# A change to a kernel

A Trainium2 kernel in raw Bass. Each change is traced through the code before it is run; then its result is given, and at the end why.

## The inputs

The reference program's inputs, by name, type and shape:

~~~text
x: float32 [32, 32, 128]
ctx_1024: float32 [32, 257, 128]
mask_BxSxS2_ik0: int32 [32, 32, 257]
mask_Bx1x1xS2_ik0: int32 [32, 1, 1, 257]
L0_xattn_Wq: float32 [128, 128]
L0_xattn_bq: float32 [128]
L0_xattn_Wk: float32 [128, 128]
L0_xattn_bk: float32 [128]
L0_xattn_Wv: float32 [128, 128]
L0_xattn_bv: float32 [128]
L0_xattn_Wo: float32 [128, 128]
L0_xattn_bo: float32 [128]
L0_attn_w_qkv: float32 [128, 384]
L0_attn_b_qkv: float32 [384]
L0_attn_w_proj: float32 [128, 128]
L0_attn_b_proj: float32 [128]
L0_ffn_ln_g: float32 [128]
L0_ffn_ln_b: float32 [128]
L0_ffn_abel_w: float32 [128, 128]
L0_ffn_abel_b: float32 [128]
L0_ffn_gate_w_moe: float32 [128, 8]
L0_ffn_gate_b_moe: float32 [8]
L0_ffn_w1: float32 [8, 128, 512]
L0_ffn_b1: float32 [8, 512]
L0_ffn_w2: float32 [8, 512, 128]
L0_ffn_b2: float32 [8, 128]
L0_ffn_gens: float32 [3, 128, 128]
L0_ffn_mix_w: float32 [256, 1]
L0_ffn_mix_b: float32 [1]
L1_xattn_Wq: float32 [128, 128]
L1_xattn_bq: float32 [128]
L1_xattn_Wk: float32 [128, 128]
L1_xattn_bk: float32 [128]
L1_xattn_Wv: float32 [128, 128]
L1_xattn_bv: float32 [128]
L1_xattn_Wo: float32 [128, 128]
L1_xattn_bo: float32 [128]
L1_attn_qK: float32 [128, 128]
L1_attn_qV: float32 [128, 128]
L1_attn_kK: float32 [128, 128]
L1_attn_kV: float32 [128, 128]
L1_attn_vK: float32 [128, 128]
L1_attn_vV: float32 [128, 128]
L1_attn_pK: float32 [128, 128]
L1_attn_pV: float32 [128, 128]
L1_attn_fK: float32 [512, 128]
L1_attn_fV: float32 [512, 128]
L1_ffn_router_w: float32 [8, 128]
L1_ffn_router_b: float32 [8]
L1_ffn_W: float32 [8, 128, 256]
L1_ffn_V: float32 [8, 128, 256]
L1_ffn_W_out: float32 [8, 256, 128]
~~~

## The kernel

This version passes the check below. Parts that the changes do not touch are left out, as marked.

~~~python
import concourse.bass as bass
from concourse import mybir
from contextlib import ExitStack
NB, NQ, NK, D = 32, 32, 257, 128
TOKENS = NB * NQ
P = 128
TILES = TOKENS // P
BPT = P // NQ
GROUPS = 2
TPG = TILES // GROUPS
GW = TPG * P
H, HD = 16, D // 16
HG = 4
HPG = H // HG
KC = NK // P
LAST = KC * P
NE, DF, DH = 8, 4 * D, 256
# ... lines 18 to 21 left out
def perceiver(nc, io, out_d):
    fp32, fp32r, i32, u32 = mybir.dt.float32, mybir.dt.float32r, mybir.dt.int32, mybir.dt.uint32
    ALU, ACT, AX = mybir.AluOpType, mybir.ActivationFunctionType, mybir.AxisListType.X
    ctx = ExitStack()
    with ctx:
        def sb(name, shape, dt=fp32):
            return ctx.enter_context(nc.sbuf_tensor(name, shape, dt))
        sems = {}
# ... lines 30 to 46 stand in the diff
            "x": {st: GROUPS for st in "cdef"}, "x_res": {st: GROUPS for st in "df"},
            "wT_p": {"m": 1, "b": 1, "d": 1, "f": 2, "g": 1}, "wT": {"m": 1, "b": 1, "d": 1, "f": 2, "g": 1},
# ... lines 49 to 52 left out
        in_stages.update({f"{w}_loaded{slot}": {"d": 16 * NE // 2, "g": n * 16 * NE // 2} for w, n in (("w1", 2), ("w2", 1)) for slot in range(2)})
# ... lines 54 to 56 left out
        def sem(name):
            name = stage_of(name)[1]
            if name not in sems:
                sems[name] = ctx.enter_context(nc.semaphore(name))
            return sems[name]
        def nth(name, n):
            stage, rest = stage_of(name)
            if stage is not None:
                stages = list(in_stages[rest])
                n = n + sum(in_stages[rest][st] for st in stages[:stages.index(stage)])
            return sem(name), n
# ... lines 68 to 70 left out
        hT = sb("hT", [P, TOKENS])
        qT = sb("qT", [P, TOKENS])
        kT = sb("kT", [P, TOKENS])
        oT = sb("oT", [P, TOKENS])
        aT = sb("aT", [P, TOKENS])
        r1 = sb("r1", [P, NB * KC * D])
        ctxT = sb("ctxT", [P, NB, NK])
# ... lines 78 to 80 left out
        r6 = sb("r6", [P, 4096])
        ctx_last = sb("ctx_last", [NB, D])
        ident = sb("ident", [P, P])
# ... lines 84 to 89 stand in the diff
        last_mask = sb("last_mask", [P, TILES, NB])
        stats = sb("stats", [P, TILES, 6])
# ... lines 92 to 102 left out
        cols = sb("cols", [P, 16])
# ... lines 104 to 137 left out
        top_f = sb("top_f", [P, TILES, 2])
# ... lines 139 to 145 stand in the diff
        e_group = sb("e_group", [4 * HG, HG])
        e_last_in = sb("e_last_in", [P, 2, BPT * HG])
# ... lines 148 to 155 stand in the diff
        f_nmax = sb("f_nmax", [P, 5, TILES])
        f_sum = sb("f_sum", [P, 5, TILES])
# ... lines 158 to 160 left out
        bank = [ctx.enter_context(nc.psum_tensor(f"bank{i}", [P, 512], fp32)) for i in range(8)]
        ctx_keys = r1[:, :].rearrange("p (b c d) -> p b c d", b=NB, c=KC)
        BQ0, BV0, BQ, BK, BV, BK0, LN_G, LN_B, BQ1, BK1, BV1 = range(11)
        def group_bank(g, k):
            return bank[4 * g + k]
        def gx(t, g):
            return t[:, g * TPG:(g + 1) * TPG, :] if len(t.shape) == 3 else t[:, g * GW:(g + 1) * GW]
# ... lines 168 to 191 left out
        def link(eng, key, ins):
            eng.wait_ge(sem("step_" + key), mark(key, ins))
# ... lines 194 to 201 left out
        def probsT(g):
            return r6[:, g * 2048:(g + 1) * 2048].rearrange("p (j a n) -> p j a n", j=TPG, a=HG)
        def b_probs(t):
            return r3[:, t * NK:(t + 1) * NK]
        def b_probsT(t):
            return r6[:, 1536 + t * LAST:1536 + (t + 1) * LAST]
        b_last = r6[:, 0:TILES * NB].rearrange("p (t b) -> p t b", t=TILES)
        b_lastT = r6[0:NB, 512:512 + TILES * P].rearrange("p (t n) -> p t n", t=TILES)
# ... lines 210 to 217 stand in the diff
                   for b in range(BPT)]
        e_v = ring(kT, 0, LAST).rearrange("p b (c d) -> p b c d", c=KC)
# ... lines 220 to 226 stand in the diff
        f_v = r1[:, F0 + 12 * D:F0 + 16 * D].rearrange("p (i d) -> p i d", i=4)
        G0 = F0 + 16 * D
        before = r1[:, G0:G0 + P]
        router_rows = r1[0:NE, G0 + P:G0 + P + D]
        picked, picked_before, kept = (r1[:, G0 + P + D + i * TILES * NE:G0 + P + D + (i + 1) * TILES * NE].rearrange("p (t e) -> p t e", t=TILES)
# ... lines 232 to 261 left out
        def _(sp):
# ... lines 263 to 267 left out
            for c, name in ((BQ0, "L0_xattn_bq"), (BV0, "L0_xattn_bv"), (BK0, "L0_xattn_bk")):
                sp.dma_start(cols[:, c:c + 1], io[name].rearrange("(p a) -> p a", a=1)).then_inc(sem("b_w_loaded"), 16)
            sp.dma_start(bo_row[:, :], io["L0_xattn_bo"].rearrange("(a n) -> a n", a=1).broadcast_to([P, D])).then_inc(sem("b_w_loaded"), 16)
# ... lines 271 to 278 left out
            for i, c in enumerate((BQ, BK, BV)):
                sp.dma_start(cols[:, c:c + 1], io["L0_attn_b_qkv"][i * D:(i + 1) * D].rearrange("(p a) -> p a", a=1)).then_inc(sem("c_w_loaded"), 16)
            sp.dma_start(bproj_row[:, :], io["L0_attn_b_proj"].rearrange("(a n) -> a n", a=1).broadcast_to([P, D])).then_inc(sem("c_w_loaded"), 16)
# ... lines 282 to 291 left out
            ):
                sp.dma_start(dst, src).then_inc(sem("d_w_loaded"), 16)
            for i, name in enumerate(("Wq", "Wk", "Wv", "Wo")):
                sp.dma_start(w_e[:, i, :], io["L1_xattn_" + name]).then_inc(sem("e_w_loaded"), 16)
            for c, name in ((BQ1, "bq"), (BK1, "bk"), (BV1, "bv")):
                sp.dma_start(cols[:, c:c + 1], io["L1_xattn_" + name].rearrange("(p a) -> p a", a=1)).then_inc(sem("e_w_loaded"), 16)
            sp.dma_start(bo1_row[:, :], io["L1_xattn_bo"].rearrange("(a n) -> a n", a=1).broadcast_to([P, D])).then_inc(sem("e_w_loaded"), 16)
            for i, name in enumerate(("qK", "kK", "vK")):
                sp.dma_start(w_b[:, i, :], io["L1_attn_" + name]).then_inc(sem("f_w_loaded"), 16)
            sp.dma_start(router_row[:, :], io["L1_ffn_router_b"].rearrange("(a n) -> a n", a=1).broadcast_to([P, NE])).then_inc(sem("g_w_loaded"), 16)
# ... lines 302 to 351 left out
        def pool_rstd(gp, ph, g, n):
            gp.wait_ge(*nth(ph + "_var", g + 1))
            sl = slice(g * TPG, (g + 1) * TPG)
# ... lines 355 to 369 left out
        def act_v_in(a_, ph, g, src, ready):
            a_.wait_ge(*nth(ready, g + 1))
# ... lines 372 to 376 left out
        def pool_inv_tok(gp, ph, g):
            gp.wait_ge(*nth(ph + "_inv", g + 1))
            for j in range(TPG):
                dst = h[:, g * TPG + j, :].rearrange("p (a h d) -> p a h d", a=HG, h=HPG)
                i = nc.gpsimd.tensor_copy(dst, head_inv[:, g, :, j * HPG:(j + 1) * HPG].unsqueeze(3).broadcast_to([P, HG, HPG, HD]))
            i.then_inc(sem(ph + "_inv_tok"), 1)
        def pool_split_w1(gp, ph, e, slot):
# ... lines 384 to 390 left out
            nc.gpsimd.tensor_tensor(low.bitcast(fp32r), w, high, ALU.subtract).then_inc(sem(ph + "_w1_split"), 1)
# ... lines 392 to 396 left out
        def _(gp):
# ... lines 398 to 439 left out
            for g in range(GROUPS):
                gp.wait_ge(*nth("d_h", g + 1))
                nc.gpsimd.tensor_tensor(gx(x, g), gx(x, g), gx(res, g), ALU.add).then_inc(sem("d_x_res"), 1)
            for g in range(GROUPS):
                gp.wait_ge(*nth("d_x_res", g + 1))
                gp.wait_ge(sem("d_abel"), g + 1)
                nc.gpsimd.tensor_tensor(gx(x, g), gx(x, g), gx(abel, g), ALU.add).then_inc(sem("d_x_abel"), 1)
            pool_split_other_w1(gp, "d")
            def prepare_keys(t, slot, b):
                if not first_batches(t):
# ... lines 450 to 464 stand in the diff
                                        ones[:, 0:HG], ALU.mult).then_inc(sem("e_p_last"), 1)
                gp.wait_ge(sem("e_inv"), BPT * t + (b + 1))
                nc.gpsimd.tensor_tensor(e_inv_tok[:, b % 2, :].rearrange("p (g f) -> p g f", g=HG),
                                        e_inv[:, b * HG:(b + 1) * HG].unsqueeze(2).broadcast_to([P, HG, NQ]),
                                        v_mask[:, :, :, :].rearrange("p g h d -> p g (h d)"), ALU.mult).then_inc(sem("e_inv_tok"), 1)
                later(prepare_keys, t, slot, b, 3)
                later(prepare_queries, t, slot, b, 3)
            for b in range(3):
                prepare_keys(0, 0, b)
            for g in range(GROUPS):
                pool_rstd(gp, "e", g, 1)
# ... lines 476 to 489 left out
            for g in range(GROUPS):
                gp.wait_ge(sem("f_x2"), g + 1)
                nc.gpsimd.tensor_tensor(gx(x, g), gx(x, g), gx(res, g), ALU.add).then_inc(sem("f_x_res"), 1)
# ... lines 493 to 652 left out
        def _(pe):
# ... lines 654 to 721 left out
            for t in range(TILES):
                pe.wait_ge(*nth("b_probsT", t + 1))
                nc.tensor.matmul(bank[t][:, 0:D], b_lastT[:, t, :], ctx_last[:, :], start=True, stop=False)
                for c in range(KC):
                    for b in range(BPT):
                        i = nc.tensor.matmul(bank[t][b * NQ:(b + 1) * NQ, 0:D], b_probsT(t)[:, c * P + b * NQ:c * P + (b + 1) * NQ],
                                             ctx_keys[:, BPT * t + b, c, :], start=False, stop=c == KC - 1,
                                             tile_position=(0, b * NQ))
# ... lines 730 to 767 left out
            def up(e, slot, first):
# ... lines 769 to 771 left out
                for n in range(8):
# ... lines 773 to 775 left out
                    split_product(bank[n % 4][:, :], slot, slice(c * P, (c + 1) * P), g).then_inc(sem("d_up"), 1)
# ... lines 777 to 846 left out
            def values(t, slot, b):
                pe.wait_ge(sem("e_prep"), BPT * t + (b + 1))
                if not (first_batches(t) and b == 0):
                    pe.wait_ge(sem("e_k"), BPT * t + b)
# ... lines 851 to 856 left out
            def scores(t, slot, b):
                pe.wait_ge(sem("e_k"), BPT * t + (b + 1))
                pe.wait_ge(sem("e_q"), BPT * t + (b + 1))
# ... lines 860 to 870 stand in the diff
                    if not (first_batches(t) and b == 0):
                        pe.wait_ge(sem(("e_pT_a", "e_pT_v")[c]), BPT * t + b)
                    for g in range(HG):
                        i = nc.tensor.transpose(bank[5 + c][:, g * P:(g + 1) * P], e_probs[b][:, g, c * P:(c + 1) * P], ident[:, :])
                    i.then_inc(sem(f"e_pT{c}"), 1)
            def outputs(t, slot, b):
# ... lines 877 to 880 left out
                for c in range(KC):
                    pe.wait_ge(sem(("e_pT_a", "e_pT_v")[c]), BPT * t + (b + 1))
                    for g in range(HG):
# ... lines 884 to 890 stand in the diff
                transpose_probs(t, slot, b)
# ... lines 892 to 900 left out
            for g in range(GROUPS):
                pe.wait_ge(*nth("e_hT", g + 1))
                nc.tensor.matmul(group_bank(g, 1)[:, :], w_e[:, 0, :], gx(hT, g), start=True, stop=True).then_inc(sem("e_q_p"), 1)
# ... lines 904 to 925 left out
            for g in range(GROUPS):
                pe.wait_ge(*nth("f_hT", g + 1))
# ... lines 928 to 940 stand in the diff
                pe.wait_ge(sem("f_akT"), g + 1)
                nc.tensor.matmul(group_bank(g, 0)[:, :], w_v[:, 1, :], gx(aT, g), start=True, stop=True).then_inc(sem("f_k_p"), 1)
            for g in range(GROUPS):
                pe.wait_ge(*nth("f_qT", g + 1))
                pe.wait_ge(*nth("f_kT", g + 1))
            pe_self_attention(pe, "f", w_v[:, 2, :])
            for g in range(GROUPS):
                pe.wait_ge(*nth("f_oT", g + 1))
# ... lines 949 to 985 stand in the diff
                pe_transpose_group(pe, g, h, 1, [("g_h", g + 1)]).then_inc(sem("g_hT_p"), 1)
# ... lines 987 to 1031 left out
        def _(a_):
            def out_of_bank(dst, src, wait, done, bias=None, scale=None):
                a_.wait_ge(*nth(wait[0], wait[1]))
                if bias is None and scale is None:
                    i = nc.scalar.activation(dst, src, ACT.Copy)
                else:
                    i = nc.scalar.activation(dst, src, ACT.Identity, bias=bias if bias is not None else 0.0,
                                             scale=scale if scale is not None else 1.0)
                i.then_inc(sem(done), 1)
# ... lines 1041 to 1044 left out
            a_.wait_ge(sem("b_w_loaded"), 16 * 5)
            for g in range(GROUPS):
                out_of_bank(gx(qT, g), group_bank(g, 2)[:, :], ("b_q_p", g + 1), "b_qT", bias=cols[:, BQ0:BQ0 + 1])
            for g in range(GROUPS):
                out_of_bank(gx(kT, g), group_bank(g, 1)[:, :], ("b_q2_p", g + 1), "b_q2")
            for n in range(0, NB // 2, 2):
                if n == ORDER - 4:
# ... lines 1052 to 1058 stand in the diff
                a_.wait_ge(sem("b_lastT"), t + 1)
                out_of_bank(b_probsT(t), bank[t][:, 0:LAST], ("b_pT", t + 1), "b_probsT")
            for t in range(TILES):
                a_.wait_ge(*nth("b_inv", t + 1))
                out_of_bank(h[:, t, :], bank[t][:, 0:D], ("b_av", t + 1), "b_o", scale=row_inv[:, t:t + 1])
# ... lines 1064 to 1067 left out
            a_.wait_ge(sem("c_w_loaded"), 16 * 6)
# ... lines 1069 to 1074 left out
            for g in range(GROUPS):
                a_.wait_ge(*nth("c_oT", g + 1))
                nc.scalar.activation(gx(oT, g), gx(oT, g), ACT.Identity, bias=cols[:, BV:BV + 1]).then_inc(sem("c_obT"), 1)
            a_.wait_ge(sem("d_w_loaded"), 160)
# ... lines 1079 to 1081 left out
            def gelu(e, slot):
                nc.scalar.activation(b1_now[:, slot, :], b1_cols[:, bass.ds(4 * e, 4)], ACT.Copy).then_inc(sem("b1_now"), 1)
                a_.wait_ge(sem("b1_now"), e + 1)
                for n in range(8):
                    c, g = n // GROUPS, n % GROUPS
                    a_.wait_ge(*nth("d_up", 8 * e + (n + 1)))
                    nc.scalar.activation(hidden(slot)[:, c, g * GW:(g + 1) * GW], bank[n % 4][:, :], ACT.Gelu,
                                         bias=b1_now[:, slot, c:c + 1]).then_inc(sem("d_gelu"), 1)
            a_.wait_ge(*nth("d_wT", 1))
            a_.wait_ge(*nth("d_top_diff", 1))
            nc.scalar.activation(top_p[:, 1, :], top_p[:, 0, :], ACT.Exp).then_inc(sem("d_top_exp"), 1)
# ... lines 1093 to 1096 left out
            for g in range(GROUPS):
                a_.wait_ge(sem("d_abel_s"), g + 1)
                nc.scalar.activation(gx(abel, g), gx(abel, g), ACT.Gelu).then_inc(sem("d_abel"), 1)
            with a_.Fori(1, NE // 2) as pair_of_experts:
                e = 2 * pair_of_experts
                gelu(e, 0)
                a_.wait_ge(sem("taylorT_p"), pair_of_experts + 1)
# ... lines 1104 to 1107 left out
            a_.wait_ge(sem("d_mix_z"), 1)
            nc.scalar.activation(mix_g[:, :], mix_z[:, 2, :], ACT.Sigmoid, bias=mix_b[:, 0:1]).then_inc(sem("d_mix_g"), 1)
            def values_out(t, slot, b):
                a_.wait_ge(sem("e_v_p"), BPT * t + (b + 1))
                nc.scalar.activation(e_v[:, b, :, :], bank[4][:, 0:LAST].rearrange("p (c d) -> p c d", c=KC), ACT.Copy).then_inc(sem("e_v"), 1)
            def exps(t, slot, b):
# ... lines 1114 to 1120 stand in the diff
                later(values_out, t, slot, b, 2)
                a_.wait_ge(sem("e_p_last_p"), BPT * t + (b + 1))
                nc.scalar.activation(e_p_lastT[:, b % 2, :], bank[7][0:BPT * HG, 2 * P:3 * P], ACT.Copy).then_inc(sem("e_p_lastT"), 1)
                a_.wait_ge(sem("e_pT0"), BPT * t + (b + 1))
# ... lines 1125 to 1127 left out
            for g in range(GROUPS):
                out_of_bank(gx(hT, g), group_bank(g, 2)[:, :], ("e_hT_p", g + 1), "e_hT")
            for g in range(GROUPS):
                out_of_bank(gx(qT, g), group_bank(g, 1)[:, :], ("e_q_p", g + 1), "e_qT", bias=cols[:, BQ1:BQ1 + 1])
            values_out(0, 0, 1)
# ... lines 1133 to 1179 stand in the diff
            a_.wait_ge(*nth("g_top_diff", 1))
            nc.scalar.activation(top_p[:, 1, :], top_p[:, 0, :], ACT.Exp).then_inc(sem("g_top_exp"), 1)
            with a_.Fori(0, NE // 2) as pair_of_experts:
                for k in range(8):
                    n = k % 4
                    a_.wait_ge(*nth("g_up", 8 * pair_of_experts + (k + 1)))
                    nc.scalar.activation(silu_b(n), bank[2 * (n % 2) + 1][:, :], ACT.Silu).then_inc(sem("g_silu"), 1)
        @block.vector
        def _(v):
            eye3 = ident[:, :].unsqueeze(1).broadcast_to([P, 3, D])
            bank3 = bank[4][:, 0:3 * P].rearrange("p (i n) -> p i n", i=3)
            def dve_expm_step(n):
                if n == 0:
                    v.wait_ge(sem("gen_loaded"), 16)
                    nc.vector.scalar_tensor_tensor(taylor[:, :, :], gen[:, :, :], 1.0 / (ORDER << SQUARINGS), eye3, ALU.mult, ALU.add).then_inc(sem("taylor"), 1)
                elif n < ORDER:
                    v.wait_ge(sem("taylor_p"), n)
                    nc.vector.scalar_tensor_tensor(taylor[:, :, :], bank3, 1.0 / ((ORDER - n) << SQUARINGS), eye3, ALU.mult, ALU.add).then_inc(sem("taylor"), 1)
# ... lines 1198 to 1203 left out
                dve_normalise(v, "b", g, x)
# ... lines 1205 to 1210 stand in the diff
            dve_expm_step(3)
# ... lines 1212 to 1217 left out
            nc.vector.tensor_copy(ctxT[:, :, LAST:NK].rearrange("p b a -> p (b a)"), bank[7][:, 0:NB]).then_inc(sem("ctxT_v"), 1)
# ... lines 1219 to 1227 left out
            for t in range(TILES + 2):
# ... lines 1229 to 1232 left out
                    v.wait_ge(sem("step_v"), masked_at[t - 1])
                    max_at[t - 1] = mark("v", nc.vector.tensor_reduce(row_max[:, t - 1:t], b_probs(t - 1), AX, ALU.max))
                if t >= 2:
                    v.wait_ge(sem("step_v"), max_at[t - 2])
                    nc.vector.tensor_scalar(row_max[:, TILES + t - 2:TILES + t - 1], row_max[:, t - 2:t - 1], -D ** -0.5, None, ALU.mult).then_inc(sem("b_max"), 1)
            for t in range(TILES):
                v.wait_ge(*nth("b_exp", t + 1))
                nc.vector.tensor_scalar(b_last[:, t, :], last_mask[:, t, :], b_probs(t)[:, LAST:NK], None, ALU.mult).then_inc(sem("b_last"), 1)
# ... lines 1241 to 1253 left out
            for g in range(GROUPS):
                v.wait_ge(*nth("c_x_bias", g + 1))
                v.wait_ge(*nth("c_projected", g + 1))
                nc.vector.tensor_tensor(gx(x, g), gx(x, g), group_bank(g, 2)[:, :].rearrange("p (j n) -> p j n", j=TPG), ALU.add).then_inc(sem("c_x"), 1)
# ... lines 1258 to 1269 left out
            nc.vector.tensor_tensor(by_expert, pick[:, 0, :, :], pick[:, 1, :, :], ALU.add).then_inc(sem("d_w_token"), 1)
            for g in range(GROUPS):
                v.wait_ge(sem("d_abel_p"), g + 1)
                nc.vector.tensor_tensor(gx(abel, g), bank[5 + g][:, :].rearrange("p (j n) -> p j n", j=TPG),
                                        abel_row[:, :].unsqueeze(1).broadcast_to([P, TPG, D]), ALU.add).then_inc(sem("d_abel_s"), 1)
# ... lines 1275 to 1303 left out
            nc.vector.tensor_tensor(mix_z[:, 2, :], mix_z[:, 0, :], mix_z[:, 1, :], ALU.add).then_inc(sem("d_mix_z"), 1)
# ... lines 1305 to 1318 left out
                dve_normalise(v, "e", g, x)
# ... lines 1320 to 1327 stand in the diff
                    nc.vector.tensor_tensor(e_v_last[:, slot, :].rearrange("p (g f) -> p g f", g=HG),
                                            bank[7][0:BPT * HG, 3 * P:4 * P].rearrange("p (g f) -> p g f", g=HG),
                                            e_group[:, :].unsqueeze(2).broadcast_to([BPT * HG, HG, NQ]), ALU.mult).then_inc(sem("e_v_last"), 1)
            def masked(t, slot, b):
                for g in range(HG):
                    n = b * HG + g
# ... lines 1334 to 1344 stand in the diff
                nc.vector.reciprocal(e_inv[:, b * HG:(b + 1) * HG], e_sum[:, b * HG:(b + 1) * HG]).then_inc(sem("e_inv"), 1)
                v.wait_ge(sem("e_pT1"), BPT * t + (b + 1))
                nc.vector.tensor_copy(e_probsT[b % 2][:, 1, :, :], bank[6][:, :].rearrange("p (g n) -> p g n", g=HG)).then_inc(sem("e_pT_v"), 1)
                later(keys_out, t, slot, b, 2)
# ... lines 1349 to 1361 stand in the diff
            masked(0, 0, 0)
            over_batches(v, dve_step)
            for g in range(GROUPS):
                v.wait_ge(*nth("e_x_bias", g + 1))
                v.wait_ge(*nth("e_projected", g + 1))
                nc.vector.tensor_tensor(gx(x, g), gx(x, g), group_bank(g, 0)[:, :].rearrange("p (j n) -> p j n", j=TPG), ALU.add).then_inc(sem("e_x"), 1)
# ... lines 1368 to 1372 left out
            def negative_max(ph, kinds, tiles, scores_of, done):
                k0, k1 = kinds
                for t in tiles:
                    i = nc.vector.tensor_reduce(f_max[:, k0:k1, t:t + 1], scores_of(t), AX, ALU.max)
                link(v, "v", i)
# ... lines 1378 to 1388 stand in the diff
                    i = nc.vector.tensor_tensor(patterns(g)[:, :, k, :], patterns(g)[:, :, k, :],
                                                f_inv[:, k, sl].unsqueeze(2).broadcast_to([P, TPG, D]), ALU.mult)
# ... lines 1391 to 1405 stand in the diff
                i.then_inc(sem("f_x2"), 1)
                v.wait_ge(sem("f_x2"), g + 1)
                dve_layer_norm(v, "f2", g, res)
# ... lines 1409 to 1426 stand in the diff
                i.then_inc(sem("f_x"), 1)
# ... lines 1428 to 1437 left out
            def gated_hidden(e, slot):
                for n in range(4):
                    c, g = n // GROUPS, n % GROUPS
                    v.wait_ge(sem("g_silu"), 4 * e + (n + 1))
                    nc.vector.tensor_tensor(hidden(slot)[:, c, g * GW:(g + 1) * GW], bank[2 * (n % 2)][:, :], silu_b(n), ALU.mult).then_inc(sem("g_hidden"), 1)
# ... lines 1443 to 1456 left out
            for g in range(GROUPS):
                v.wait_ge(*nth("g_acc", 2 * NE + (g + 1)))
                nc.vector.tensor_tensor(gx(x, g), gx(x, g), gx(moe, g), ALU.add).then_inc(sem("x_final"), 1)
# ... lines 1460 to 1475 left out
~~~

## The check

Each version is built for the chip and then run in the instruction-level simulator with its race detector on. The run must end, and the outputs must be finite and agree with the reference within bounds. A version can fail by a data race, a semaphore race, a deadlock, NaN or inf, wrong values, a read of memory that it has not written, or a refusal by the build. The simulator fills memory that was never written with NaN and refuses most reads of bytes that still belong to an earlier tile.

## Change 1, to the kernel above

~~~diff
--- before.py
+++ after.py
@@ -30,17 +30,10 @@
         norms = ("b", "c", "d", "e", "f", "f2", "g")
         in_stages = {name: {st: GROUPS for st in norms} for name in ("var", "rstd", "h", "hT_p", "hT")}
         in_stages.update({name: {"b": n, "c": m, "f": m} for name, n, m in
-                          (("inv", TILES, GROUPS), ("probsT", TILES, TILES))})
-        in_stages.update({
-            "scores": {"b": TILES, "c": GROUPS, "f3": TILES, "f": GROUPS, "fp": GROUPS, "ff": TILES},
-            "max": {"b": TILES, "f3": GROUPS, "fp": GROUPS, "ff": TILES},
-            "exp": {"b": TILES, "c": GROUPS, "f3": GROUPS, "f": GROUPS, "fp": GROUPS, "ff": TILES},
-            "pT": {"b": TILES, "c": TILES, "f3": 3 * GROUPS, "f": TILES, "fp": GROUPS, "ff": TILES},
-            "out": {"c": GROUPS, "f": GROUPS, "fp": GROUPS, "ff": GROUPS},
-        })
+                          (("scores", TILES, GROUPS), ("exp", TILES, GROUPS), ("inv", TILES, GROUPS), ("pT", TILES, TILES), ("probsT", TILES, TILES))})
         in_stages.update({name: {"c": n, "f": n} for name, n in
                           (("v_in", GROUPS), ("v", TILES), ("v_heads", TILES), ("k_heads", GROUPS), ("shifted", GROUPS * HG), ("inv_tok", GROUPS),
-                           ("inv_rows", GROUPS), ("oT", GROUPS), ("k_p", GROUPS), ("kT", GROUPS))})
+                           ("out", GROUPS), ("inv_rows", GROUPS), ("oT", GROUPS), ("k_p", GROUPS), ("kT", GROUPS))})
         in_stages.update({
             "q_p": {st: GROUPS for st in "bcef"}, "qT": {st: GROUPS for st in "bcef"},
             "x_bias": {st: GROUPS for st in "bce"}, "obT": {st: GROUPS for st in "ce"}, "projected": {st: GROUPS for st in "ce"},
@@ -84,6 +77,9 @@
         ones = sb("ones", [P, P])
         blk = sb("blk", [P, HG, HPG])
         head_mask = sb("head_mask", [P, HPG])
+        minus_mask = sb("minus_mask", [P, HPG])
+        same_q = sb("same_q", [P, NQ])
+        e_sum_q = sb("e_sum_q", [P, BPT, NQ])
         v_mask = sb("v_mask", [P, HG, HPG, HD])
         causal4 = sb("causal4", [P, BPT, NQ])
         causal = sb("causal", [P, NQ])
@@ -139,7 +135,7 @@
         top_p = sb("top_p", [P, 3, TILES])
         pick = sb("pick", [P, 2, TILES, NE])
         w_token = sb("w_token", [P, NE, TILES])
-        w_tokenT = sb("w_tokenT", [NE, TOKENS])
+        w_tokenT = r6[0:NE, 3 * TOKENS:4 * TOKENS]
         w_e = sb("w_e", [P, 4, D])
         bo1_row = sb("bo1_row", [P, D])
         e_group16 = sb("e_group16", [4 * HG, BPT, HG])
@@ -148,8 +144,7 @@
         e_v_last = sb("e_v_last", [BPT * HG, 2, D])
         e_p_last = sb("e_p_last", [P, BPT, BPT * HG])
         e_p_lastT = sb("e_p_lastT", [BPT * HG, 2, P])
-        e_max = sb("e_max", [P, BPT * HG])
-        e_nmax = sb("e_nmax", [P, BPT * HG])
+        e_min = sb("e_min", [P, BPT * HG])
         e_sum = sb("e_sum", [P, BPT * HG])
         e_inv = sb("e_inv", [P, BPT * HG])
         f_max = sb("f_max", [P, 5, TILES])
@@ -210,8 +205,9 @@
         b_mask = r4[:, 0:TILES * NK].rearrange("p (t k) -> p t k", t=TILES)
         def ring(t, at, n):
             return t[:, at:at + BPT * n].rearrange("p (b n) -> p b n", b=BPT)
-        e_k, e_keep, e_add = (ring(r1, i * BPT * NK, NK) for i in range(3))
-        e_q = ring(r1, 3 * BPT * NK, HG * P)
+        EVEN = NK + 1
+        e_k, e_keep, e_add = (ring(r1, i * BPT * EVEN, EVEN) for i in range(3))
+        e_q = ring(r1, 3 * BPT * EVEN, P)
         e_mask = [r6[:, i * BPT * NK:(i + 1) * BPT * NK].bitcast(i32).rearrange("p (b k) -> p b k", b=BPT) for i in range(2)]
         e_ctx = ring(r6, 2 * BPT * NK, LAST)
         e_probs = [(r3[:, b * HG * NK:(b + 1) * HG * NK] if b < 3 else r4[:, 0:HG * NK]).rearrange("p (g k) -> p g k", g=HG)
@@ -220,7 +216,7 @@
         e_probsT = [r4[:, HG * NK + i * KC * 512:HG * NK + (i + 1) * KC * 512].rearrange("p (c g n) -> p c g n", c=KC, g=HG) for i in range(2)]
         e_inv_tok = aT[:, 0:2 * P].rearrange("p (s n) -> p s n", s=2)
         e_scaled = h[:, 0:2, :].rearrange("p s (h q) -> p s h q", h=HPG)
-        F0 = 5 * BPT * NK
+        F0 = 5 * BPT * EVEN
         w_v = r1[:, F0:F0 + 4 * D].rearrange("p (i d) -> p i d", i=4)
         f_k = r1[:, F0 + 4 * D:F0 + 8 * D].rearrange("p (i d) -> p i d", i=4)
         f_kT = r1[:, F0 + 8 * D:F0 + 12 * D]
@@ -450,15 +446,15 @@
                     wait_alone(gp, "e_scores", HG * (BPT * t + (b - BPT + 1)))
                 if b == 0:
                     wait_alone(gp, f"e_mask_loaded{slot}", 8 * (t - slot) + 16)
-                nc.gpsimd.tensor_scalar(e_keep[:, b, :], e_mask[slot][:, b, :], 0, 0.0, ALU.is_equal, ALU.is_equal)
+                nc.gpsimd.tensor_scalar(e_keep[:, b, 0:NK], e_mask[slot][:, b, :], 0, 0.0, ALU.is_equal, ALU.is_equal)
                 if b == 0:
                     nc.gpsimd.tensor_copy(e_last_in[:, slot, :].rearrange("p (b g) -> p b g", b=BPT),
                                           ctxT[:, bass.ds(BPT * t, BPT), LAST:NK].broadcast_to([P, BPT, HG]))
                 nc.gpsimd.tensor_copy(e_ctx[:, b, :], ctxT[:, bass.ds(BPT * t + b, 1), 0:LAST].rearrange("p a k -> p (a k)")).then_inc(sem("e_prep"), 1)
             def prepare_queries(t, slot, b):
-                nc.gpsimd.tensor_tensor(e_q[:, b, :].rearrange("p (g h q) -> p g h q", g=HG, h=HPG),
-                                        qT[:, bass.ds(t * P + b * NQ, NQ)].unsqueeze(1).unsqueeze(1).broadcast_to([P, HG, HPG, NQ]),
-                                        blk[:, :, :].unsqueeze(3).broadcast_to([P, HG, HPG, NQ]), ALU.mult).then_inc(sem("e_q"), 1)
+                nc.gpsimd.tensor_tensor(e_q[:, b, :].rearrange("p (h q) -> p h q", h=HPG),
+                                        qT[:, bass.ds(t * P + b * NQ, NQ)].unsqueeze(1).broadcast_to([P, HPG, NQ]),
+                                        minus_mask[:, :].unsqueeze(2).broadcast_to([P, HPG, NQ]), ALU.mult).then_inc(sem("e_q"), 1)
             def pool_step(t, slot, b):
                 gp.wait_ge(sem("e_exp"), BPT * t + (b + 1))
                 nc.gpsimd.tensor_tensor(e_p_last[:, b, b * HG:(b + 1) * HG], e_probs[b][:, :, LAST:NK].rearrange("p g a -> p (g a)"),
@@ -860,11 +856,13 @@
                 if not (first_batches(t) and b == 0):
                     pe.wait_ge(sem("e_masked"), BPT * t + b)
                 for g in range(HG):
-                    nc.tensor.matmul(bank[g][:, 0:NK], e_q[:, b, g * P:(g + 1) * P], e_k[:, b, :], start=True, stop=True).then_inc(sem("e_scores"), 1)
+                    rows = slice(g * NQ, (g + 1) * NQ)
+                    nc.tensor.matmul(bank[g][:, 0:NK], e_q[rows, b, :], e_k[rows, b, 0:NK], start=True, stop=True,
+                                     tile_position=(g * NQ, 0)).then_inc(sem("e_scores"), 1)
             def transpose_probs(t, slot, b):
                 pe.wait_ge(sem("e_p_last"), BPT * t + (b + 1))
                 if not (first_batches(t) and b == 0):
-                    pe.wait_ge(sem("e_done"), BPT * t + b)
+                    pe.wait_ge(sem("e_done"), (BPT + 1) * t + b)
                 nc.tensor.transpose(bank[7][0:BPT * HG, 2 * P:3 * P], e_p_last[:, b, :], ident[:, :]).then_inc(sem("e_p_last_p"), 1)
                 pe.wait_ge(sem("e_exp"), BPT * t + (b + 1))
                 for c in range(KC):
@@ -884,7 +882,7 @@
                         nc.tensor.matmul(bank[7][g * NQ:(g + 1) * NQ, 0:P], e_v[:, b, c, g * NQ:(g + 1) * NQ],
                                          e_probsT[b % 2][:, c, g, :], start=False, stop=c == KC - 1, tile_position=(0, g * NQ))
                 pe.wait_ge(sem("e_inv_tok"), BPT * t + (b + 1))
-                nc.tensor.transpose(bank[7][:, P:2 * P], e_inv_tok[:, b % 2, :], ident[:, :]).then_inc(sem("e_out"), 1)
+                nc.tensor.matmul(bank[7][:, P + b * NQ:P + (b + 1) * NQ], e_inv_tok[:, b % 2, :], same_q[:, :], start=True, stop=True).then_inc(sem("e_out"), 1)
             def pe_step(t, slot, b):
                 later(scores, t, slot, b, 1)
                 later(values, t, slot, b, 2)
@@ -928,13 +926,13 @@
                 for j in range(TPG):
                     t = g * TPG + j
                     nc.tensor.matmul(group_bank(g, j)[:, 0:3 * D], hT[:, t * P:(t + 1) * P], w_bT[:, 0:3, :].rearrange("p i n -> p (i n)"),
-                                     start=True, stop=True).then_inc(sem("f3_scores"), 1)
+                                     start=True, stop=True).then_inc(sem("f_scores3"), 1)
             for g in range(GROUPS):
                 pe.wait_ge(sem("f_patterns"), g + 1)
                 for k in range(3):
                     for j in range(TPG):
                         i = nc.tensor.transpose(group_bank(g, k)[:, j * P:(j + 1) * P], patterns(g)[:, j, k, :], ident[:, :])
-                    i.then_inc(sem("f3_pT"), 1)
+                    i.then_inc(sem("f_patterns_T"), 1)
             for g in range(GROUPS):
                 pe.wait_ge(sem("f_aqT"), g + 1)
                 nc.tensor.matmul(group_bank(g, 3)[:, :], w_v[:, 0, :], gx(hT, g), start=True, stop=True).then_inc(sem("f_q_p"), 1)
@@ -949,37 +947,37 @@
                 for j in range(TPG):
                     t = g * TPG + j
                     i = nc.tensor.matmul(group_bank(g, 2)[:, j * P:(j + 1) * P], oT[:, t * P:(t + 1) * P], w_aT[:, 3, :], start=True, stop=True)
-                i.then_inc(sem("fp_scores"), 1)
-            for g in range(GROUPS):
-                pe.wait_ge(*nth("fp_exp", g + 1))
+                i.then_inc(sem("f_p_scores"), 1)
+            for g in range(GROUPS):
+                pe.wait_ge(sem("f_p_exp"), g + 1)
                 for j in range(TPG):
                     i = nc.tensor.transpose(group_bank(g, 3)[:, j * P:(j + 1) * P], p_probs(g)[:, j, :], ident[:, :])
-                i.then_inc(sem("fp_pT"), 1)
+                i.then_inc(sem("f_pp_T_p"), 1)
             for g in range(GROUPS):
                 pe.wait_ge(sem("f_ppT"), g + 1)
                 for j in range(TPG):
                     t = g * TPG + j
                     i = nc.tensor.matmul(group_bank(g, 0)[:, j * P:(j + 1) * P], aT[:, t * P:(t + 1) * P], w_v[:, 3, :], start=True, stop=True)
-                i.then_inc(sem("fp_out"), 1)
+                i.then_inc(sem("f_p_out"), 1)
             for g in range(GROUPS):
                 pe_transpose_group(pe, g, h, 1, [("f2_h", g + 1)]).then_inc(sem("f2_hT_p"), 1)
             for g in range(GROUPS):
                 pe.wait_ge(*nth("f2_hT", g + 1))
                 for j in range(TPG):
                     t = g * TPG + j
-                    nc.tensor.matmul(group_bank(g, j)[:, :], hT[:, t * P:(t + 1) * P], f_kT, start=True, stop=True).then_inc(sem("ff_scores"), 1)
-            for g in range(GROUPS):
-                for j in range(TPG):
-                    pe.wait_ge(*nth("ff_exp", g * TPG + j + 1))
+                    nc.tensor.matmul(group_bank(g, j)[:, :], hT[:, t * P:(t + 1) * P], f_kT, start=True, stop=True).then_inc(sem("f_f_scores"), 1)
+            for g in range(GROUPS):
+                for j in range(TPG):
+                    pe.wait_ge(sem("f_f_exp"), g * TPG + j + 1)
                     for c in range(4):
                         i = nc.tensor.transpose(group_bank(g, j)[:, c * P:(c + 1) * P], f_probs(g)[:, j, c, :], ident[:, :])
-                    i.then_inc(sem("ff_pT"), 1)
+                    i.then_inc(sem("f_f_T"), 1)
             for g in range(GROUPS):
                 pe.wait_ge(sem("f_fT"), TPG * (g + 1))
                 for j in range(TPG):
                     for c in range(4):
                         i = nc.tensor.matmul(group_bank(g, 0)[:, j * P:(j + 1) * P], probsT(g)[:, j, c, :], f_v[:, c, :], start=c == 0, stop=c == 3)
-                i.then_inc(sem("ff_out"), 1)
+                i.then_inc(sem("f_f_out"), 1)
             pe.wait_ge(sem("g_w_loaded"), 32)
             nc.tensor.transpose(bank[2][:, 0:NE], router_rows[:, :], ident[0:NE, 0:NE]).then_inc(sem("g_wT_p"), 1)
             for g in range(GROUPS):
@@ -1052,7 +1050,7 @@
                     out_of_bank(taylorT[:, :, :], bank[5][:, 0:3 * P].rearrange("p (i n) -> p i n", i=3), ("taylorT_p", 1), "taylorT")
                 out_of_bank(ctxT[:, 2 * n:2 * n + 2, 0:LAST], bank[n % 4][:, :].rearrange("p (b k) -> p b k", b=2), ("ctxT_p", n + 1), "ctxT_a")
             for t in range(TILES):
-                a_.wait_ge(*nth("b_max", t + 1))
+                a_.wait_ge(sem("b_max"), t + 1)
                 nc.scalar.activation(b_probs(t), b_probs(t), ACT.Exp, bias=row_max[:, TILES + t:TILES + t + 1], scale=D ** -0.5,
                                      accum_out=row_sum[:, t:t + 1]).then_inc(sem("b_exp"), 1)
             for t in range(TILES):
@@ -1114,7 +1112,7 @@
                 a_.wait_ge(sem("e_masked"), BPT * t + (b + 1))
                 for g in range(HG):
                     n = b * HG + g
-                    i = nc.scalar.activation(e_probs[b][:, g, :], e_probs[b][:, g, :], ACT.Exp, bias=e_nmax[:, n:n + 1], scale=HD ** -0.5,
+                    i = nc.scalar.activation(e_probs[b][:, g, :], e_probs[b][:, g, :], ACT.Exp, bias=e_min[:, n:n + 1], scale=-1.0,
                                              accum_out=e_sum[:, n:n + 1])
                 i.then_inc(sem("e_exp"), 1)
             def act_step(t, slot, b):
@@ -1133,47 +1131,47 @@
             exps(0, 0, 0)
             over_batches(a_, act_step)
             for g in range(GROUPS):
-                a_.wait_ge(sem("e_done"), BPT * TPG * (g + 1))
+                a_.wait_ge(sem("e_done"), (BPT + 1) * TPG * (g + 1))
                 nc.scalar.activation(gx(oT, g), gx(oT, g), ACT.Identity, bias=cols[:, BV1:BV1 + 1]).then_inc(sem("e_obT"), 1)
             out_of_bank(w_bT[:, 0:3, :], bank[2][:, 0:3 * P].rearrange("p (i n) -> p i n", i=3), ("f_wT_p", 1), "f_wT")
             out_of_bank(f_kT, bank[3][:, :], ("f_wT_p", 2), "f_wT")
             for g in range(GROUPS):
                 out_of_bank(gx(hT, g), group_bank(g, 1)[:, :], ("f_hT_p", g + 1), "f_hT")
             for g in range(GROUPS):
-                a_.wait_ge(*nth("f3_max", g + 1))
+                a_.wait_ge(sem("f_max3"), g + 1)
                 for j in range(TPG):
                     t = g * TPG + j
                     for k in range(3):
                         i = nc.scalar.activation(patterns(g)[:, j, k, :], group_bank(g, j)[:, k * D:(k + 1) * D], ACT.Exp,
                                                  bias=f_nmax[:, k, t:t + 1], scale=D ** -0.5, accum_out=f_sum[:, k, t:t + 1])
-                i.then_inc(sem("f3_exp"), 1)
+                i.then_inc(sem("f_exp3"), 1)
             for g in range(GROUPS):
                 for k, (dst, name) in enumerate(((hT, "f_aqT"), (aT, "f_akT"), (oT, "f_vT"))):
-                    out_of_bank(gx(dst, g), group_bank(g, k)[:, :], ("f3_pT", 3 * g + k + 1), name)
+                    out_of_bank(gx(dst, g), group_bank(g, k)[:, :], ("f_patterns_T", 3 * g + k + 1), name)
             for g in range(GROUPS):
                 out_of_bank(gx(qT, g), group_bank(g, 3)[:, :], ("f_q_p", g + 1), "f_qT")
                 out_of_bank(gx(kT, g), group_bank(g, 0)[:, :], ("f_k_p", g + 1), "f_kT")
             act_self_attention(a_, "f", oT, "f_vT")
             for g in range(GROUPS):
-                a_.wait_ge(*nth("fp_max", g + 1))
+                a_.wait_ge(sem("f_p_max"), g + 1)
                 for j in range(TPG):
                     t = g * TPG + j
                     i = nc.scalar.activation(p_probs(g)[:, j, :], group_bank(g, 2)[:, j * D:(j + 1) * D], ACT.Exp,
                                              bias=f_nmax[:, 3, t:t + 1], scale=D ** -0.5, accum_out=f_sum[:, 3, t:t + 1])
-                i.then_inc(sem("fp_exp"), 1)
-            for g in range(GROUPS):
-                out_of_bank(gx(aT, g), group_bank(g, 3)[:, :], ("fp_pT", g + 1), "f_ppT")
+                i.then_inc(sem("f_p_exp"), 1)
+            for g in range(GROUPS):
+                out_of_bank(gx(aT, g), group_bank(g, 3)[:, :], ("f_pp_T_p", g + 1), "f_ppT")
             for g in range(GROUPS):
                 out_of_bank(gx(hT, g), group_bank(g, 1)[:, :], ("f2_hT_p", g + 1), "f2_hT")
             for g in range(GROUPS):
                 for j in range(TPG):
                     t = g * TPG + j
-                    a_.wait_ge(*nth("ff_max", t + 1))
+                    a_.wait_ge(sem("f_f_max"), t + 1)
                     nc.scalar.activation(f_probs(g)[:, j, :, :].rearrange("p c n -> p (c n)"), group_bank(g, j)[:, :], ACT.Exp,
-                                         bias=f_nmax[:, 4, t:t + 1], scale=D ** -0.5, accum_out=f_sum[:, 4, t:t + 1]).then_inc(sem("ff_exp"), 1)
-            for g in range(GROUPS):
-                for j in range(TPG):
-                    out_of_bank(probsT(g)[:, j, :, :], group_bank(g, j)[:, :].rearrange("p (c n) -> p c n", c=4), ("ff_pT", g * TPG + j + 1), "f_fT")
+                                         bias=f_nmax[:, 4, t:t + 1], scale=D ** -0.5, accum_out=f_sum[:, 4, t:t + 1]).then_inc(sem("f_f_exp"), 1)
+            for g in range(GROUPS):
+                for j in range(TPG):
+                    out_of_bank(probsT(g)[:, j, :, :], group_bank(g, j)[:, :].rearrange("p (c n) -> p c n", c=4), ("f_f_T", g * TPG + j + 1), "f_fT")
             out_of_bank(routerT[:, :], bank[2][:, 0:NE], ("g_wT_p", 1), "g_wT")
             for g in range(GROUPS):
                 out_of_bank(gx(hT, g), group_bank(g, 1)[:, :], ("g_hT_p", g + 1), "g_hT")
@@ -1205,6 +1203,9 @@
             dve_expm_step(1)
             link(v, "v", nc.vector.tensor_reduce(head_mask[:, :], blk[:, :, :].rearrange("p g h -> p h g"), AX, ALU.add))
             link(v, "v", nc.vector.tensor_reduce(causal[:, :], causal4[:, :, :].rearrange("p b k -> p k b"), AX, ALU.add))
+            link(v, "v", nc.vector.tensor_scalar(minus_mask[:, :], head_mask[:, :], -HD ** -0.5, None, ALU.mult))
+            link(v, "v", nc.vector.tensor_reduce(same_q[:, :], ident[:, :].rearrange("p (h q) -> p q h", h=HPG), AX, ALU.add))
+            nc.vector.memset(e_keep[:, :, NK:EVEN], 0.0)
             i = nc.vector.tensor_copy(iota8[:, :], iota_i[:, :])
             link(v, "v", nc.vector.tensor_reduce(e_group[:, :], e_group16[:, :, :].rearrange("p b g -> p g b"), AX, ALU.add))
             dve_expm_step(2)
@@ -1320,8 +1321,8 @@
             def keys_out(t, slot, b):
                 v.wait_ge(sem("e_prep"), BPT * t + (b + 1))
                 v.wait_ge(sem("e_k_p"), BPT * t + (b + 1))
-                nc.vector.scalar_tensor_tensor(e_k[:, b, :], bank[4][:, 0:NK], cols[:, BK1:BK1 + 1], e_keep[:, b, :], ALU.add, ALU.mult).then_inc(sem("e_k"), 1)
-                nc.vector.tensor_scalar(e_add[:, b, :], e_keep[:, b, :], 1.0, 10000.0 * HD ** 0.5, ALU.subtract, ALU.mult).then_inc(sem("e_add"), 1)
+                nc.vector.scalar_tensor_tensor(e_k[:, b, 0:NK], bank[4][:, 0:NK], cols[:, BK1:BK1 + 1], e_keep[:, b, 0:NK], ALU.add, ALU.mult).then_inc(sem("e_k"), 1)
+                nc.vector.tensor_scalar(e_add[:, b, :], e_keep[:, b, :], 1.0, -10000.0, ALU.subtract, ALU.mult).then_inc(sem("e_add"), 1)
             def last_values_out(t, slot, b):
                 if b == 0:
                     v.wait_ge(sem("e_v_last_p"), t + 1)
@@ -1334,11 +1335,9 @@
                     if g == 0:
                         wait_alone(v, "e_add", BPT * t + (b + 1))
                     wait_alone(v, "e_scores", HG * (BPT * t + b) + (g + 1))
-                    i = nc.vector.tensor_tensor_reduce(out=e_probs[b][:, g, :], in0=bank[g][:, 0:NK], in1=e_add[:, b, :], scale=1.0,
-                                                       scalar=-3e38, op0=ALU.add, op1=ALU.max, accum_out=e_max[:, n:n + 1])
-                i.then_inc(sem("e_max"), 1)
-                v.wait_ge(sem("e_max"), BPT * t + (b + 1))
-                nc.vector.tensor_scalar(e_nmax[:, b * HG:(b + 1) * HG], e_max[:, b * HG:(b + 1) * HG], -HD ** -0.5, None, ALU.mult).then_inc(sem("e_masked"), 1)
+                    i = nc.vector.tensor_tensor_reduce(out=e_probs[b][:, g, :], in0=bank[g][:, 0:NK], in1=e_add[:, b, 0:NK], scale=1.0,
+                                                       scalar=3e38, op0=ALU.add, op1=ALU.min, accum_out=e_min[:, n:n + 1])
+                i.then_inc(sem("e_masked"), 1)
             def dve_step(t, slot, b):
                 later(masked, t, slot, b, 1)
                 v.wait_ge(sem("e_exp"), BPT * t + (b + 1))
@@ -1349,13 +1348,15 @@
                 v.wait_ge(sem("e_out"), BPT * t + (b + 1))
                 if b == 2:
                     later(last_values_out, t, slot, b, 2)
-                nc.vector.tensor_copy(e_scaled[:, 0, :, :], bank[7][:, P:2 * P].rearrange("p (h q) -> p h q", h=HPG)).then_inc(sem("e_scale"), 1)
-                v.wait_ge(sem("e_scale"), BPT * t + (b + 1))
-                nc.vector.tensor_tensor(e_scaled[:, 1, :, :], bank[7][:, 0:P].rearrange("p (h q) -> p h q", h=HPG), e_scaled[:, 0, :, :],
-                                        ALU.mult).then_inc(sem("e_scaled"), 1)
-                v.wait_ge(sem("e_scaled"), BPT * t + (b + 1))
-                nc.vector.tensor_reduce(oT[:, bass.ds(t * P + b * NQ, NQ)], e_scaled[:, 1, :, :].rearrange("p h q -> p q h"),
-                                        AX, ALU.add).then_inc(sem("e_done"), 1)
+                nc.vector.tensor_tensor(e_scaled[:, b % 2, :, :], bank[7][:, 0:P].rearrange("p (h q) -> p h q", h=HPG),
+                                        head_mask[:, :].unsqueeze(2).broadcast_to([P, HPG, NQ]), ALU.mult).then_inc(sem("e_done"), 1)
+                v.wait_ge(sem("e_done"), (BPT + 1) * t + (b + 1))
+                i = nc.vector.tensor_reduce(e_sum_q[:, b, :], e_scaled[:, b % 2, :, :].rearrange("p h q -> p q h"), AX, ALU.add)
+                if b == BPT - 1:
+                    i.then_inc(sem("e_sums"), 1)
+                    v.wait_ge(sem("e_sums"), t + 1)
+                    nc.vector.tensor_tensor(oT[:, bass.ds(t * P, P)], bank[7][:, P:2 * P], e_sum_q[:, :, :].rearrange("p b q -> p (b q)"),
+                                            ALU.mult).then_inc(sem("e_done"), 1)
             keys_out(0, 0, 0)
             last_values_out(0, 0, 0)
             keys_out(0, 0, 1)
@@ -1378,11 +1379,11 @@
                 a, b = tiles[0], tiles[-1] + 1
                 nc.vector.tensor_scalar(f_nmax[:, k0:k1, a:b], f_max[:, k0:k1, a:b], -D ** -0.5, None, ALU.mult).then_inc(sem(done), 1)
             for g in range(GROUPS):
-                v.wait_ge(*nth("f3_scores", TPG * (g + 1)))
+                v.wait_ge(sem("f_scores3"), TPG * (g + 1))
                 negative_max("f", (0, 3), range(g * TPG, (g + 1) * TPG),
-                             lambda t: group_bank(t // TPG, t % TPG)[:, 0:3 * D].rearrange("p (k n) -> p k n", k=3), "f3_max")
-            for g in range(GROUPS):
-                v.wait_ge(*nth("f3_exp", g + 1))
+                             lambda t: group_bank(t // TPG, t % TPG)[:, 0:3 * D].rearrange("p (k n) -> p k n", k=3), "f_max3")
+            for g in range(GROUPS):
+                v.wait_ge(sem("f_exp3"), g + 1)
                 sl = slice(g * TPG, (g + 1) * TPG)
                 link(v, "v", nc.vector.reciprocal(f_inv[:, 0:3, sl], f_sum[:, 0:3, sl]))
                 for k in range(3):
@@ -1391,15 +1392,15 @@
                 i.then_inc(sem("f_patterns"), 1)
             dve_self_attention(v, "f", True)
             for g in range(GROUPS):
-                v.wait_ge(*nth("fp_scores", g + 1))
+                v.wait_ge(sem("f_p_scores"), g + 1)
                 sl = slice(g * TPG, (g + 1) * TPG)
                 link(v, "v", nc.vector.tensor_reduce(f_max[:, 3, sl], group_bank(g, 2)[:, :].rearrange("p (j n) -> p j n", j=TPG), AX, ALU.max))
-                nc.vector.tensor_scalar(f_nmax[:, 3, sl], f_max[:, 3, sl], -D ** -0.5, None, ALU.mult).then_inc(sem("fp_max"), 1)
-            for g in range(GROUPS):
-                v.wait_ge(*nth("fp_exp", g + 1))
+                nc.vector.tensor_scalar(f_nmax[:, 3, sl], f_max[:, 3, sl], -D ** -0.5, None, ALU.mult).then_inc(sem("f_p_max"), 1)
+            for g in range(GROUPS):
+                v.wait_ge(sem("f_p_exp"), g + 1)
                 sl = slice(g * TPG, (g + 1) * TPG)
                 link(v, "v", nc.vector.reciprocal(f_inv[:, 3, sl], f_sum[:, 3, sl]))
-                v.wait_ge(*nth("fp_out", g + 1))
+                v.wait_ge(sem("f_p_out"), g + 1)
                 for j in range(TPG):
                     t = g * TPG + j
                     i = nc.vector.scalar_tensor_tensor(res[:, t, :], group_bank(g, 0)[:, j * P:(j + 1) * P], f_inv[:, 3, t:t + 1], res[:, t, :], ALU.mult, ALU.add)
@@ -1409,18 +1410,18 @@
             for g in range(GROUPS):
                 dve_normalise(v, "f2", g, res)
             for t in range(TILES):
-                v.wait_ge(*nth("ff_scores", t + 1))
+                v.wait_ge(sem("f_f_scores"), t + 1)
                 link(v, "v", nc.vector.tensor_reduce(f_max[:, 4, t:t + 1], group_bank(t // TPG, t % TPG)[:, :], AX, ALU.max))
-                nc.vector.tensor_scalar(f_nmax[:, 4, t:t + 1], f_max[:, 4, t:t + 1], -D ** -0.5, None, ALU.mult).then_inc(sem("ff_max"), 1)
+                nc.vector.tensor_scalar(f_nmax[:, 4, t:t + 1], f_max[:, 4, t:t + 1], -D ** -0.5, None, ALU.mult).then_inc(sem("f_f_max"), 1)
             for g in range(GROUPS):
                 nc.vector.memset(gx(moe, g), 0.0).then_inc(sem("g_acc"), 1)
             nc.vector.memset(picked_before[:, 0, :], 0.0)
             for g in range(GROUPS):
-                v.wait_ge(*nth("ff_exp", TPG * (g + 1)))
+                v.wait_ge(sem("f_f_exp"), TPG * (g + 1))
                 sl = slice(g * TPG, (g + 1) * TPG)
                 link(v, "v", nc.vector.reciprocal(f_inv[:, 4, sl], f_sum[:, 4, sl]))
                 v.wait_ge(*nth("f_x_res", g + 1))
-                v.wait_ge(*nth("ff_out", g + 1))
+                v.wait_ge(sem("f_f_out"), g + 1)
                 for j in range(TPG):
                     t = g * TPG + j
                     i = nc.vector.scalar_tensor_tensor(x[:, t, :], group_bank(g, 0)[:, j * P:(j + 1) * P], f_inv[:, 4, t:t + 1], x[:, t, :], ALU.mult, ALU.add)
~~~

### Trace

1. Hunks in order.
- `in_stages`: "scores", "exp" and "pT" shrink to b, c, f; "out" to c, f; "max" goes.
- New tensors `minus_mask`, `same_q`, `e_sum_q`.
- `w_tokenT` moves into r6, rows 0:8, columns 3072:4096.
- `e_max` and `e_nmax` become `e_min`.
- `EVEN = 258`: new offsets in r1 for `e_k`, `e_keep`, `e_add`, `e_q`, and F0.
- Pool: `e_keep` written on 0:NK; `e_q` is one 128-wide block.
- PE: scores become four K=32 row tiles into banks 0 to 3; the `e_done` count becomes 5 per tile; `e_out` becomes a matmul with `same_q` into bank 7.
- f semaphores renamed on PE, ACT and DVE.
- ACT: exp with `bias=e_min`, scale -1.
- DVE: two linked set-up instructions and a memset of `e_keep[:, :, NK:EVEN]` in the opening part; new `keys_out`, `masked` and tail of `dve_step`.

2. Semaphore names. `f_scores3`, `f_p_scores`, `f_f_scores`, `f_max3`, `f_p_max`, `f_f_max`, `f_exp3`, `f_p_exp`, `f_f_exp`, `f_patterns_T`, `f_pp_T_p`, `f_f_T`, `f_p_out` and `f_f_out` each have an increment and waits under the same name. Counts: `f_patterns_T` gets 3 per group, and ACT waits for 3g+k+1. `f_f_T` gets 1 per tile, and ACT waits for g*TPG+j+1. `b_max` gets one per tile, and its wait is t+1. The total number of semaphores cannot be formed from the printed lines. The removed `e_max`, `e_scale` and `e_scaled` lose their printed waits with them.

3. Score arithmetic. Is the row-tiled product the same? Rows g*32 to g*32+31 hold the four heads of group g. `head_mask` sums `blk` over g, so within those rows it equals `blk[:, g, :]`; the other rows contributed zero before. `minus_mask` carries -HD^-0.5, so the bank holds minus the scaled score. `e_add` is (keep-1)*-10000, which is 0 or +10000. The minimum of the sum is minus the maximum, and exp(-s + min) is the old softmax. The row tiles write four different banks, so the collision of different row tiles in one bank does not arise. Start partitions 0, 32, 64, 96 match `tile_position=(g*NQ, 0)`. `e_min` columns b*HG onward are rewritten a tile later, after DVE waited for the earlier `e_exp`. This part is sound.

4. Output arithmetic. `same_q[p, q']` is 1 where p mod 32 is q', so the `e_out` matmul gives `e_inv` of (h, q') on row (g, h, d). The multiply by `head_mask` and the sum over h pick the same head from bank 7, and the last product lands at column t*128 + b*32 + q, the layout of `oT`. Columns P+b*32 for b=0..2 must survive until b=3. Each later `start=True` clears bits only; the Trainium skill, on the PSUM page, says `first_mm` clears bits and not data. Nothing printed writes P:2P otherwise.

5. `e_done` counts. At t=0 the multiplies raise it to 1, 2, 3, 4 and the `oT` product raises it to 5. PE at (0,1) waits for 1, at (0,3) for 3, at (1,0) for 5*1+0=5, at (1,1) for 6. So before PE writes bank 7 at (1,0), the read of P:2P has ended. ACT waits for 5*4=20 and 40, the totals after four and eight tiles. DVE waits for 5t+b+1 before each reduce. Slot b%2 of `e_scaled` is rewritten two batches later, after a wait on an `e_done` increment issued behind the reduce. `e_sum_q` is covered by `e_sums` at t+1, and its rewrite at (t+1,0) follows a wait for 5(t+1)+1.

6. r1 layout. `e_k` is 0:1032, `e_keep` 1032:2064, `e_add` 2064:3096, `e_q` 3096:3608, F0 is 5160, G0 is 7208, and `picked` through `kept` end at 7656 of 8192. All in bounds.

7. Who else owns r1? `ctx_keys = r1[:, :].rearrange("p (b c d) -> p b c d", b=NB, c=KC)` covers all 8192 columns throughout stage b. The new line is

`nc.vector.memset(e_keep[:, :, NK:EVEN], 0.0)`

It writes columns 1032 + 258b + 257, which are 1289, 1547, 1805 and 2063, on all partitions. In `ctx_keys` terms: 1289 = 5*256+9, so batch 5, c=0, d=9; 1547 is batch 6, d=11; 1805 is batch 7, d=13; 2063 is batch 8, d=15. These are live context bytes.

8. When does it run? It stands between `dve_expm_step(1)` and `dve_expm_step(2)`, right after `dve_normalise(v, "b", g, x)`. That is ahead of `nc.vector.tensor_copy(ctxT[:, :, LAST:NK]...` and ahead of the b softmax. The readers of `ctx_keys` come later: `nc.tensor.matmul(bank[t][b * NQ:(b + 1) * NQ, 0:D], b_probsT(t)..., ctx_keys[:, BPT * t + b, c, :]` at t=1 reads batches 5, 6 and 7, and at t=2 batch 8. So the context has to be brought into r1 before that, around the time the memset runs.

9. Does anything order the memset with that fill? The memset carries no `then_inc`. The instructions just before it are `link` calls, whose waits are on `step_v`, DVE's own chain; before those come `gen_loaded` and `taylor_p`, none of which speaks of the context. The lines that load r1, and those at 1198 to 1203, are left out, but the printed neighbours contain no wait for the load. The opposite direction, a load that waits for this memset, would need an increment at or after the memset, and a context load that waits on DVE's set-up has no trace in the printed code.

10. Follow both orders. Load last: the context overwrites the pads, and the pads then feed only the 258th column of `e_add`, which nobody reads since `masked` takes `0:NK`. The numbers would be right, yet the two writes overlap with no order. Memset last: one feature of four batches becomes 0 in the b product, and also in the context transposes that fill `ctxT` if they come after it. The unordered pair is there whichever order comes out.

11. `w_tokenT` in r6. `e_ctx` is 2056:3080 and overlaps 3072:3080 on rows 0:8, only for b=3. `prepare_keys` is first called for b=0..2, and b=3 comes from `pool_step(0, 0, 0)` after `e_exp`, well behind stage d. `b_probsT` ends at 3584 but belongs to stage b. `probsT(1)` covers it in c and in f, before and after stage d. Other uses of r6 in stage d are left out. No fault follows from the printed lines.

12. Weighing. The attention rewrite, the counts and the renames hold. The fault is the early memset into r1 while r1 is `ctx_keys`: an unordered write against the context load. The race detector should report that before any value is compared; were an unseen wait to order it after the load, zeros in live context would give wrong values instead. The forecast is a data race.

Verdict before the run: it fails with a data race (chance of passing: 5 in 100).

### Result

The version failed with a data race.

~~~text
RaceCondition: Single-core race (core 0)
WRITE(r1) without proper synchronization with prior op WRITE(r1) that updates ctx_loaded0 to 16, but this WRITE only waited on ctx_loaded0 >= 0. The prior op is SDMA packets on HWDGE queue of SP (qSPDynamicHW) engines 0,1,2,3,4,5,6,7,8,9,10,11,12,13,14,15 (#12 on engine 0).
Prior Instruction I-64 :  SP DMACopy out=[dt.float32@r1_set:[[8192, 128], [256, 8], [1, 128]]] in=[dt.float32@in_ctx_1024_set:[[128, 128], [32896, 8], [1, 128]]] queue=qSPDynamicHW mode=Copy oob_is_err=True cce_op=AluOpType.bypass single_packet=False ant_dge_precooked=True  update:S[ctx_loaded0]+=16
Current Instruction I-4902 : DVE Memset wait:S[step_v]>=8 out=[dt.float32@r1_set+1289:[[8192, 128], [258, 4]]] mode=Const constant=0 
~~~

## Trying a fix

Steps 7 to 9 found it: I-4902 is the pad memset, `r1_set+1289` with `[258, 4]`, holding only `step_v` >= 8. I-64 is the SP context load it meets, raising `ctx_loaded0` to 16, of which the memset waited for 0.

~~~diff
--- before.py
+++ after.py
@@ -1206,5 +1206,4 @@
             link(v, "v", nc.vector.tensor_scalar(minus_mask[:, :], head_mask[:, :], -HD ** -0.5, None, ALU.mult))
             link(v, "v", nc.vector.tensor_reduce(same_q[:, :], ident[:, :].rearrange("p (h q) -> p q h", h=HPG), AX, ALU.add))
-            nc.vector.memset(e_keep[:, :, NK:EVEN], 0.0)
             i = nc.vector.tensor_copy(iota8[:, :], iota_i[:, :])
             link(v, "v", nc.vector.tensor_reduce(e_group[:, :], e_group16[:, :, :].rearrange("p b g -> p g b"), AX, ALU.add))
@@ -1358,4 +1357,6 @@
                     nc.vector.tensor_tensor(oT[:, bass.ds(t * P, P)], bank[7][:, P:2 * P], e_sum_q[:, :, :].rearrange("p b q -> p (b q)"),
                                             ALU.mult).then_inc(sem("e_done"), 1)
+            v.wait_ge(sem("e_prep"), BPT - 1)
+            link(v, "v", nc.vector.memset(e_keep[:, :, NK:EVEN], 0.0))
             keys_out(0, 0, 0)
             last_values_out(0, 0, 0)
~~~

The memset now follows Pool's first three writes of `e_keep`, so it inherits the order that makes r1 free for stage e. Pool issues them before `pool_rstd` of e, so waiting for 3 should not deadlock. The link orders the pads before `keys_out` reads them; Pool writes only 0:NK. The risks are an unseen use of the pad columns, the left-out `mark`, and a second fault in bank 7 or r6 hidden until now. Chance of passing: 80 in 100.

The patched version passed the check.

The pass confirms that the pads are written late enough and before `keys_out` reads them; the patched version was not run on a chip. It cures the fault and keeps the even width. It gives up only the early place of the memset. A count of 1 instead of `BPT - 1` was not tried. That r1 is free for the pads by then rests partly on left-out lines, and the pass supports it in the simulator.

## Why change 1 failed

The Trainium skill, on the DMA page, makes the completion semaphore the ordering a kernel author has, and the early memset over the context load's destination had no wait on it, direct or inherited. Before the change the first printed write of `e_keep` was Pool's in `prepare_keys`, behind its waits on `d_h`, `d_x_res` and `d_abel`, which likely follow stage b's last context reads. On a chip, zeros could land on live context and give wrong values.

The trace in hindsight. The forecast of a data race was right. Steps 7 and 9 decided it: the four columns and the missing wait, both confirmed by the message.

Step 8 is false in "right after `dve_normalise`": `dve_expm_step(1)` and four `link` lines stand between.

Step 10 is too wide in "one feature of four batches becomes 0": the four columns lie in c=0, so 128 of 257 keys per batch lose it.

Step 9 rested on left-out load lines; the message settles that doubt. Step 11 left the use of r6 in stage d open; the pass answers it for the simulator.

To carry over. When a change adds an early initialising write to a view of a buffer that stages share, compute its columns in the buffer's earlier view, and require that the write is ordered, directly or through another engine, after that view's load and last readers.
